# A change to a kernel

A Trainium2 kernel in raw Bass. Each change is traced through the code before it is run; then its result is given, and at the end why.

## The inputs

From the reference program:

~~~python
kernel_name = 'mk_audio_tower_d1_tok_aud1d768_r4_1e7425'
~~~

The reference program's inputs, by name, type and shape:

~~~text
x: float32 [32, 40000]
L0_tok_mel_filters: float32 [40, 51]
L0_tok_dct: float32 [13, 40]
L0_tok_w_proj: float32 [13, 192]
L0_tok_b_proj: float32 [192]
L0_attn_norm1_w: float32 [192]
L0_attn_norm2_w: float32 [192]
L0_attn_wq: float32 [192, 512]
L0_attn_wk: float32 [192, 512]
L0_attn_wv: float32 [192, 192]
L0_attn_wo: float32 [192, 192]
L0_attn_bo: float32 [192]
L0_attn_u_param: float32 [8, 64]
L0_attn_v_param: float32 [8, 64]
L0_attn_w_pos: float32 [8, 64, 32]
L0_attn_w1: float32 [192, 384]
L0_attn_b1: float32 [384]
L0_attn_w2: float32 [384, 192]
L0_attn_b2: float32 [192]
L0_ffn_gate_weight: float32 [16, 192]
L0_ffn_Wg: float32 [16, 768, 192]
L0_ffn_Wu: float32 [16, 768, 192]
L0_ffn_Wd: float32 [16, 192, 768]
L0_ffn_Ws_g: float32 [384, 192]
L0_ffn_Ws_u: float32 [384, 192]
L0_ffn_Ws_d: float32 [192, 384]
~~~

## The kernel

This version passes the check below. Parts that the changes do not touch are left out, as marked.

~~~python
import math
from contextlib import ExitStack
import numpy as np
import concourse.bass as bass
from concourse import mybir
F32 = mybir.dt.float32
ALU = mybir.AluOpType
ACT = mybir.ActivationFunctionType
AX_X = mybir.AxisListType.X
BATCH, AUDIO = 32, 40000
FRAME_LEN, FRAME_STEP = 100, 160
FRAMES = 1 + (AUDIO - FRAME_LEN) // FRAME_STEP
BINS = FRAME_LEN // 2 + 1
MELS, MFCC, D = 40, 13, 192
HEADS, DK = 8, 64
DV = D // HEADS
N_POS = 32
DFF = 2 * D
EPS = 1e-5
TOKENS = BATCH * FRAMES
EXPERTS, TOP_K = 16, 2
CAPACITY = math.ceil(TOKENS / EXPERTS * TOP_K)
F_EXP = 4 * D
F_SH = F_EXP // 2
TP = 125
NT = FRAMES // TP
KD = 96
NK = D // KD
PAIRS = HEADS // 2
RANGE = 125
ND = 2 * RANGE + 1
PITCH = 2 * FRAMES - 1
SLOTS = HEADS + 2
SCALE = 1.0 / math.sqrt(DK)
SROW = D + EXPERTS
EXP_SET = "exp_and_others"
def dft_table():
    n = np.arange(FRAME_LEN, dtype=np.float64)
    window = 0.54 - 0.46 * np.cos(2.0 * np.pi * n / (FRAME_LEN - 1))
    angle = 2.0 * np.pi * np.outer(n, np.arange(BINS)) / FRAME_LEN
    return (np.concatenate([np.cos(angle), np.sin(angle)], 1) * window[:, None]).astype(np.float32)
def basis_table():
    half = N_POS // 2
    rate = np.exp(np.log(np.float32((FRAMES + 1) / 2.0)) / np.float32(half)).astype(np.float32)
    widths = rate ** np.arange(1, half + 1, dtype=np.float32)
    assert widths[-1] < RANGE + 1
    dist = np.arange(-RANGE, RANGE + 1).astype(np.float32)
    inside = (np.abs(dist)[None, :] <= widths[:, None]).astype(np.float32)
    return np.concatenate([inside, np.sign(dist)[None, :] * inside], 0)
def apart(eng, ready, *waits):
    waits = [(s, v if isinstance(v, int) else eng.to_reg(v)) for s, v in waits]
    eng.wait_ge(*ready)
    for s, v in waits:
        if not isinstance(v, int) or v > 0:
            eng.wait_ge(s, v)
def tower(nc, w, hx_d, bias_d, h1_d, xs_d, xnT_d, scT_d, sem, n_batch=BATCH):
    ctx = ExitStack()
    def sb(name, shape, dt=F32):
        return ctx.enter_context(nc.sbuf_tensor("sb_" + name, shape, dt))
    def pb(name, shape):
        return ctx.enter_context(nc.psum_tensor("ps_" + name, shape, F32))
    with ctx:
        ident = sb("ident", [128, 128])
# ... lines 64 to 68 left out
        wk = sb("wk", [KD, NK, HEADS * DK])
# ... lines 70 to 126 left out
        xs = sb("xs", [TP, NT, SROW])
        xnT = sb("xnT", [KD, NK, FRAMES])
        sige = sb("sige", [TP, NT, EXPERTS])
# ... lines 130 to 134 left out
        tps = pb("tps", [128, 512])
        cps = pb("cps", [128, 512])
        w_ld = sem("w_ld")
        READY = (w_ld, W_LOADS)
# ... lines 139 to 143 left out
        t_mm = sem("t_mm")
        t_ev = sem("t_ev")
# ... lines 146 to 162 left out
        c_mm = sem("c_mm")
        c_ev = sem("c_ev")
        c_ch = sem("c_ch")
        c_xb = sem("c_xb")
        d_ch = sem("d_ch")
        c_sg = sem("c_sg")
        c_st = sem("c_st")
        scT_st = sem("scT_st")
        T_USES, C_USES, Q_USES = 5, 8, 14
        T_CHAIN, C_CHAIN, D_CHAIN = 13, 6, 8
        QK_SLOT = {1: 0, 3: 1, 5: 2, 7: 3}
        R_SLOT = {s: s - 2 for s in range(2, 10)}
        T_SLOT = {1: 0, 2: 1, 4: 2, 5: 3}
        QK_USE = [0, 3, 6, 9]
        R_USE = [1, 2, 4, 5, 7, 8, 10, 11]
        V_USE = [12, 13]
        def wait(eng, s, value):
            if not isinstance(value, int) or value > 0:
                eng.wait_ge(s, value)
        def q_freed(eng, b, use):
            wait(eng, q_ev[use % 2], 2 * (Q_USES // 2 * b + use // 2))
        def q_evacuated(eng, b, use):
            wait(eng, q_ev[use % 2], 2 * (Q_USES // 2 * b + use // 2 + 1))
        def rounds(eng, body):
            last = n_batch - 1
            def at(i):
                return [(i - j) if 0 <= i - j <= last else None for j in range(4)]
            head = min(3, n_batch + 3)
            for i in range(head):
                body(*at(i))
            if n_batch > 3:
                with eng.Fori(3, n_batch) as i:
                    body(i, i - 1, i - 2, i - 3)
            for i in range(max(head, n_batch), n_batch + 3):
                body(*at(i))
        def bank2(ps, n, rows):
            return ps[0:rows, 0:2 * n].rearrange("p (t n) -> p t n", t=2)
        block = ctx.enter_context(nc.Block())
        @block.sync
        def _(sp):
# ... lines 203 to 219 left out
            for dst, src in loads:
                sp.dma_start(dst, src).then_inc(w_ld, 16)
            sp.wait_ge(z_set, 1)
            for h in range(HEADS):
                for t in range(NT):
                    sp.dma_start(bias_d[h, t * TP:(t + 1) * TP, :], zeros[:]).then_inc(zero_st, 16)
            def body(bt, bq, bb_, bc):
                for s in range(SLOTS):
                    if bt is not None and s == 0:
                        wait(sp, t_mm, T_USES * bt - 4)
                        sp.dma_start(frames[:], w["frames"][:, bass.ds(bt * FRAMES, FRAMES)]).then_inc(fr_ld, 16)
                    if bt is not None and s == 8:
                        wait(sp, t_ch, T_CHAIN * bt + 11)
                        sp.dma_start(hx_d[bass.ds(bt * FRAMES, FRAMES), :].rearrange("(t p) n -> p t n", p=TP), hx[:]).then_inc(hx_st, 16)
                    if bb_ is not None and s + 2 < HEADS:
                        load_bias(bb_, s + 2)
                    if bq is not None and s in R_SLOT:
                        h = R_SLOT[s]
                        q_evacuated(sp, bq, R_USE[h])
                        wait(sp, bsk_ld[h % 4], 16 * (2 * (bq - 1) + h // 4 + 1))
                        if isinstance(bq, int) and bq == 0 and h == 0:
                            sp.wait_ge(zero_st, 16 * HEADS * NT)
                        dst = bias_d[h, :, FRAMES - 1 - RANGE:FRAMES + RANGE].rearrange("(t p) n -> p t n", p=TP)
                        sp.dma_start(dst, rsb[:, h % 2]).then_inc(r_st[h % 2], 16)
                    if bq is not None and s >= 8:
                        load_bias(bq, s - 8)
                    if bc is not None and s == 9:
                        sl = bass.ds(bc * FRAMES, FRAMES)
                        wait(sp, c_ev, C_USES * bc + 7)
                        wait(sp, c_sg, 2 * bc + 2)
                        sp.dma_start(h1_d[sl, :].rearrange("(t p) n -> p t n", p=TP), h1[:]).then_inc(c_st, 16)
                        sp.dma_start(xnT_d[:, sl].rearrange("(k p) n -> p k n", p=KD), xnT[:]).then_inc(c_st, 16)
                        sp.dma_start(xs_d[sl, :].rearrange("(t p) n -> p t n", p=TP), xs[:]).then_inc(c_st, 16)
                    if bb_ is not None and s == 9:
                        apart(sp, READY, (hx_st, 16 * (bb_ + 1)), (c_xb, bb_))
                        sp.dma_start(hxl[:], hx_d[bass.ds(bb_ * FRAMES, FRAMES), :].rearrange("(t p) n -> p t n", p=TP)).then_inc(hxl_ld, 16)
            def load_bias(b, h):
                wait(sp, r_st[h % 2], 16 * (4 * b + h // 2 + 1))
                wait(sp, s_add, 2 * (HEADS * b + h - 4) + 2)
                base = bias_d[h, 0:1, FRAMES - 1:FRAMES]
                src = bass.AP(base.tensor, base.offset, [[PITCH - 1, TP], [(PITCH - 1) * TP, NT], [1, FRAMES]])
                sp.dma_start(bsk[:, h % 4], src).then_inc(bsk_ld[h % 4], 16)
            rounds(sp, body)
            sp.wait_ge(c_st, 48 * n_batch)
            sp.wait_ge(hx_st, 16 * n_batch)
        @block.gpsimd
        def _(pool):
            g = nc.gpsimd
            g.memset(zeros[:], 0.0).then_inc(z_set, 1)
            g.memset(mfcc[:], 1.0).then_inc(z_set, 1)
            g.memset(kz[:], 0.0).then_inc(z_set, 1)
            g.memset(vz[:], 0.0).then_inc(z_set, 1)
            g.memset(wbz[:], 0.0).then_inc(z_set, 1)
            g.memset(tiny[:], 1e-6).then_inc(z_set, 1)
            g.memset(power[:], -0.5).then_inc(z_set, 1)
            pool.wait_ge(w_ld, W_LOADS)
            pool.wait_ge(z_set, 7)
            def body(bt, bq, bb_, bc):
                for s in range(SLOTS):
                    if bc is not None and s == 0:
                        pool.wait_ge(hxl_ld, 16 * (bc + 1))
                        g.tensor_tensor(hxl[:], hxl[:], bb[:], ALU.add).then_inc(c_hb, 1)
                    if bt is not None and s == 5:
                        pool.wait_ge(t_ch, T_CHAIN * bt + 8)
                        g.tensor_tensor(t_y[:], t_v[:], power[:], ALU.pow).then_inc(t_ch, 1)
                    if bc is not None and s == 1:
                        pool.wait_ge(c_ch, C_CHAIN * bc + 3)
                        g.tensor_tensor(c_y[:], c_v[:], power[:, 0:NT], ALU.pow).then_inc(c_ch, 1)
                        g.tensor_tensor(xb[:], x1[:], hxl[:, :, 0:D], ALU.add).then_inc(c_xb, 1)
                    if bc is not None and s == 6:
                        pool.wait_ge(d_ch, D_CHAIN * bc + 5)
                        g.tensor_tensor(d_y[:], d_v[:], power[:, 0:NT], ALU.pow).then_inc(d_ch, 1)
                    if bc is not None and s == 9:
                        pool.wait_ge(c_ev, C_USES * bc + 8)
                        g.dma_start(scT_d[:, bass.ds(bc * FRAMES, FRAMES)], scT[:]).then_inc(scT_st, 16)
            rounds(pool, body)
            pool.wait_ge(scT_st, 16 * n_batch)
        @block.scalar
        def _(act):
            a = nc.scalar
            a.preload_act_table_set(EXP_SET)
            act.wait_ge(w_ld, W_LOADS)
            act.wait_ge(z_set, 7)
            def body(bt, bq, bb_, bc):
                for s in range(SLOTS):
                    if bb_ is not None and s < HEADS:
                        n = HEADS * bb_ + s
                        for t in range(NT):
                            act.wait_ge(s_add, 2 * n + t + 1)
                            if t == 0:
                                wait(act, pt_mm, n - 1)
                            a.activation(prob[:, s % 2, t], ssb[:, s % 2, t], ACT.Exp, bias=mx[:, s % 2, t:t + 1],
                                         scale=-1.0, accum_out=rs[:, s % 2, t:t + 1]).then_inc(p_exp, 1)
                    if bt is not None and s == 1:
                        act.wait_ge(t_mm, T_USES * bt + 1)
                        a.activation(sq[:], tps[0:2 * BINS, 0:FRAMES], ACT.Square).then_inc(t_ev, 1)
                    if bt is not None and s == 4:
                        act.wait_ge(t_mm, T_USES * bt + 3)
                        a.activation(mfcc[0:MFCC], tps[0:MFCC, 0:FRAMES], ACT.Copy).then_inc(t_ev, 1)
                    if bt is not None and s == 5:
                        act.wait_ge(t_mm, T_USES * bt + 4)
                        wait(act, hx_st, 16 * bt)
                        a.activation(hx[:, :, 0:D], bank2(tps, D, TP), ACT.Copy).then_inc(t_ev, 1)
                    if bq is not None and s in R_SLOT:
                        h = R_SLOT[s]
                        act.wait_ge(q_mm, Q_USES * bq + R_USE[h] + 1)
                        wait(act, r_st[h % 2], 16 * (4 * bq + h // 2))
                        a.activation(rsb[:, h % 2], bank2(qps[R_USE[h] % 2], ND, TP), ACT.Copy).then_inc(q_ev[R_USE[h] % 2], 2)
                    if bq is not None and s in QK_SLOT:
                        p = QK_SLOT[s]
                        act.wait_ge(q_mm, Q_USES * bq + QK_USE[p] + 1)
                        ps = bank2(qps[QK_USE[p] % 2], FRAMES, 128)
                        wait(act, s_mm, HEADS * (bq - 1) + 2 * p + 2)
                        a.activation(qu[:, p], ps[:, 0], ACT.Identity, bias=ucol[:, p:p + 1])
                        a.activation(qv[:, p], ps[:, 0], ACT.Identity, bias=vcol[:, p:p + 1])
                        a.activation(kz[0:64, 2 * p], ps[0:64, 1], ACT.Copy)
                        a.activation(kz[64:128, 2 * p + 1], ps[64:128, 1], ACT.Copy).then_inc(q_ev[QK_USE[p] % 2], 2)
                    if bc is not None and s == 0:
                        b0 = C_CHAIN * bc
                        act.wait_ge(c_ev, C_USES * bc + 1)
                        a.activation(junk[:], x1[:, 0], ACT.Square, accum_out=ss[:, 0:1]).then_inc(c_ch, 1)
                        act.wait_ge(c_ch, b0 + 1)
                        a.activation(junk[:], x1[:, 1], ACT.Square, accum_out=ss[:, 1:2]).then_inc(c_ch, 1)
                    if bt is not None and s == 3:
                        act.wait_ge(t_mm, T_USES * bt + 2)
                        a.activation(logmel[:], tps[0:MELS, 0:FRAMES], ACT.Ln, bias=tiny[:, 0:1]).then_inc(t_ev, 1)
                    if bc is not None and s == 3:
                        act.wait_ge(c_mm, C_USES * bc + 3)
                        ps = bank2(cps, FRAMES, 128)
                        a.activation(gT[:, 0], ps[:, 0], ACT.Gelu, bias=b1[:, 0:1])
                        a.activation(gT[:, 1], ps[:, 1], ACT.Gelu, bias=b1[:, 1:2]).then_inc(c_ev, 1)
                        act.wait_ge(c_mm, C_USES * bc + 4)
                        a.activation(gT[:, 2], ps[:, 0], ACT.Gelu, bias=b1[:, 2:3]).then_inc(c_ev, 1)
                        a.preload_act_table_set(EXP_SET)
                    if bc is not None and s == 8:
                        act.wait_ge(c_mm, C_USES * bc + 7)
                        a.activation(sige[:], cps[0:TP, 0:NT * EXPERTS].rearrange("p (t n) -> p t n", t=NT), ACT.Exp, scale=-1.0).then_inc(c_ev, 1)
            rounds(act, body)
        @block.vector
        def _(dve):
# ... lines 360 to 366 left out
            def body(bt, bq, bb_, bc):
                for s in range(SLOTS):
# ... lines 369 to 433 left out
                    if bc is not None and s == 5:
# ... lines 435 to 437 left out
                        wait(dve, c_st, 48 * bc)
                        v.tensor_tensor(h1[:], bank2(cps, D, TP), xb[:], ALU.add).then_inc(c_ev, 1)
                        dve.wait_ge(c_ev, C_USES * bc + 5)
                        for t in range(NT):
                            v.bn_stats(c_stats[:, t], h1[:, t]).then_inc(d_ch, 1)
                        apart(dve, READY, (d_ch, b0 + 2))
                        for t in range(NT):
                            v.bn_aggr(c_mv[:, t], c_stats[:, t]).then_inc(d_ch, 1)
                        dve.wait_ge(d_ch, b0 + 4)
                        v.tensor_scalar(d_v[:], c_mv[:, :, 1], EPS, None, ALU.add).then_inc(d_ch, 1)
                    if bc is not None and s == 6:
                        b0 = D_CHAIN * bc
                        wait(dve, c_st, 48 * bc)
                        dve.wait_ge(d_ch, b0 + 6)
                        for t in range(NT):
                            v.tensor_scalar(xs[:, t, 0:D], h1[:, t], c_mv[:, t, 0:1], d_y[:, t:t + 1], ALU.subtract, ALU.mult).then_inc(d_ch, 1)
                    if bt is not None and s == 6:
                        b0 = T_CHAIN * bt
                        wait(dve, hx_st, 16 * bt)
                        dve.wait_ge(t_ch, b0 + 9)
                        for t in range(NT):
                            v.tensor_scalar(hx[:, t, D:2 * D], hx[:, t, 0:D], t_mv[:, t, 0:1], t_y[:, t:t + 1], ALU.subtract, ALU.mult).then_inc(t_ch, 1)
                        for t in range(NT):
                            dve.wait_ge(t_ch, b0 + 10 + t)
                            v.tensor_scalar(h1n[:, t], hx[:, t, D:2 * D], t_y[:, NT + t:NT + t + 1], None, ALU.mult).then_inc(t_ch, 1)
                    if bc is not None and s == 7:
                        dve.wait_ge(c_mm, C_USES * bc + 6)
                        v.tensor_copy(xnT[:], bank2(cps, FRAMES, KD)).then_inc(c_ev, 1)
                    if bc is not None and s == 8:
                        dve.wait_ge(c_ev, C_USES * bc + 7)
                        v.tensor_scalar(sige[:], sige[:], 1.0, None, ALU.add).then_inc(c_sg, 1)
                        dve.wait_ge(c_sg, 2 * bc + 1)
                        v.reciprocal(xs[:, :, D:SROW], sige[:]).then_inc(c_sg, 1)
                    if bc is not None and s == 9:
                        dve.wait_ge(c_mm, C_USES * bc + 8)
                        wait(dve, scT_st, 16 * bc)
                        v.tensor_copy(scT[:], cps[0:EXPERTS, 0:FRAMES]).then_inc(c_ev, 1)
                    if bb_ is not None and 1 <= s <= HEADS:
                        n = HEADS * bb_ + s - 1
# ... lines 477 to 481 left out
        def _(pe):
# ... lines 483 to 489 left out
            pe.wait_ge(z_set, 7)
            def transposes(ps, src, s):
                for k in range(NK):
                    for t in range(NT):
                        ins = nc.tensor.transpose(ps[:, k, t * TP:(t + 1) * TP], src[:, t, k * KD:(k + 1) * KD], ident[0:TP, 0:TP])
                ins.then_inc(s, 1)
            def natural(ps, lhsT, rhs, s):
                nk = rhs.shape[1]
                for t in range(NT):
                    for k in range(nk):
                        ins = m(ps[:, t], lhsT[:, k, t * TP:(t + 1) * TP], rhs[:, k], start=k == 0, stop=k == nk - 1)
                ins.then_inc(s, 1)
            def body(bt, bq, bb_, bc):
                for s in range(SLOTS):
# ... lines 504 to 568 left out
                    if bc is not None and s == 7:
                        pe.wait_ge(d_ch, D_CHAIN * bc + D_CHAIN)
                        pe.wait_ge(c_ev, C_USES * bc + 5)
                        transposes(bank2(cps, FRAMES, KD), xs[:, :, 0:D], c_mm)
                    if bc is not None and s == 8:
                        pe.wait_ge(c_ev, C_USES * bc + 6)
                        natural(cps[0:TP, 0:NT * EXPERTS].rearrange("p (t n) -> p t n", t=NT), xnT, gate, c_mm)
                    if bc is not None and s == 9:
                        pe.wait_ge(c_sg, 2 * bc + 2)
                        for t in range(NT):
                            ins = nc.tensor.transpose(cps[0:EXPERTS, t * TP:(t + 1) * TP], xs[:, t, D:SROW], ident[0:TP, 0:TP])
                        ins.then_inc(c_mm, 1)
                    if bb_ is not None and 1 <= s <= HEADS:
                        n = HEADS * bb_ + s - 1
                        pe.wait_ge(p_nrm, 2 * n + 2)
                        wait(pe, pt_ev, n)
                        for j in range(NT):
# ... lines 586 to 605 left out
                    if bt is not None and s == 9:
                        pe.wait_ge(t_ch, T_CHAIN * bt + T_CHAIN)
                        pe.wait_ge(t_ev, T_USES * bt + 4)
                        transposes(bank2(tps, FRAMES, KD), h1n, t_mm)
            rounds(pe, body)
W_LOADS = 16 * (21 + 2 * NT)
BF16 = mybir.dt.bfloat16
I32 = mybir.dt.int32
U32 = mybir.dt.uint32
CHUNK = 500
CHUNKS = TOKENS // CHUNK
CT = CHUNK // TP
MS = F_SH // 128
SPLIT = 128 // EXPERTS
SPAN = TOKENS // SPLIT
BLOCKS = SPAN // TP
SCORE_BITS = 30
LO = 32
def expert_blocks():
    p = np.arange(128)
    return (p[:, None] // SPLIT == p[None, :] // SPLIT).astype(np.float32)
def expert_before():
    p = np.arange(128)
    return expert_blocks() * (p[:, None] < p[None, :]).astype(np.float32)
def shared_and_route(nc, w, h1_d, xnT_d, scT_d, out_d, hi_all, lo_all, sem):
    ctx = ExitStack()
    def sb(name, shape, dt=F32):
        return ctx.enter_context(nc.sbuf_tensor("sh_" + name, shape, dt))
    def pb(name, shape):
        return ctx.enter_context(nc.psum_tensor("shp_" + name, shape, F32))
    with ctx:
        ident = sb("ident", [128, 128])
        wg = sb("wg", [KD, NK, F_SH])
        wu = sb("wu", [KD, NK, F_SH])
        wd = sb("wd", [128, MS, D])
        blocks = sb("blocks", [128, 128])
        before = sb("before", [128, 128])
# ... lines 643 to 660 left out
        gps = [pb(f"g{i}", [128, CHUNK]) for i in range(2)]
        ups = [pb(f"u{i}", [128, CHUNK]) for i in range(2)]
# ... lines 663 to 669 left out
        gu_mm = sem("sh_gu_mm")
        g_ev = sem("sh_g_ev")
        h_ev = sem("sh_h_ev")
# ... lines 673 to 680 left out
        K_CHAIN = 3
        def wait(eng, s, value):
            if not isinstance(value, int) or value > 0:
                eng.wait_ge(s, value)
        def chunks(eng, body):
            for i in range(2):
                body(i, i)
            with eng.Fori(1, CHUNKS // 2) as j:
                for i in range(2):
                    body(2 * j + i, i)
        block = ctx.enter_context(nc.Block())
        @block.sync
        def _(sp):
            sp.dma_start(sc[:], scT_d.rearrange("e (c n) -> (e c) n", n=SPAN)).then_inc(sc_ld, 16)
            for dst, src in ((wg[:], w["WsgT"].rearrange("(k p) n -> p k n", p=KD)),
                             (wu[:], w["WsuT"].rearrange("(k p) n -> p k n", p=KD)),
                             (wd[:], w["WsdT"].rearrange("(k p) n -> p k n", p=128)),
                             (ident[:], w["ident"]), (blocks[:], w["blocks"]), (before[:], w["before"])):
                sp.dma_start(dst, src).then_inc(w_ld, 16)
            def body(c, par):
                wait(sp, y_ev, 2 * (c - 1))
                sp.dma_start(xT[:, par], xnT_d[:, bass.ds(c * CHUNK, CHUNK)].rearrange("(k p) n -> p k n", p=KD)).then_inc(x_ld[par], 16)
                sp.dma_start(res[:, par], h1_d[bass.ds(c * CHUNK, CHUNK), :].rearrange("(t p) n -> p t n", p=TP)).then_inc(x_ld[par], 16)
            chunks(sp, body)
        @block.scalar
        def _(act):
            a = nc.scalar
            def body(c, par):
                for m in range(MS):
                    n = MS * c + m
                    act.wait_ge(gu_mm, 2 * n + 1)
                    wait(act, h_ev, n - 1)
                    a.activation(sg[:, (MS * par + m) % 2], gps[(MS * par + m) % 2][:], ACT.Silu).then_inc(g_ev, 1)
                act.wait_ge(y_ev, 2 * c + 2)
                act.dma_start(out_d[bass.ds(c * CHUNK, CHUNK), :].rearrange("(t p) n -> p t n", p=TP), y[:, par]).then_inc(y_st[par], 16)
            chunks(act, body)
            for i in range(2):
                act.wait_ge(y_st[i], 16 * (CHUNKS // 2))
# ... lines 719 to 726 left out
            def count(k):
                wait(dve, k_ch, K_CHAIN * k)
                v.tensor_tensor(cand[:], thr[:], bit[:], ALU.bitwise_or).then_inc(k_ch, 1)
                dve.wait_ge(k_ch, K_CHAIN * k + 1)
                v.tensor_scalar(hit[:], sc[:], cand[:].bitcast(F32), 0.0, ALU.is_ge, ALU.add, accum_out=cnt[:]).then_inc(k_cnt, 1)
            def update(k):
                dve.wait_ge(k_mm, k + 1)
                v.tensor_scalar(take[:], kps[:], float(CAPACITY), None, ALU.is_ge).then_inc(k_ch, 1)
                dve.wait_ge(k_ch, K_CHAIN * k + 2)
                v.tensor_single_scalar(bit[:], bit[:], 1, ALU.logical_shift_right)
                v.copy_predicated(thr[:], take[:], cand[:]).then_inc(k_ch, 1)
            def gated(c, par, m):
                n = MS * c + m
                dve.wait_ge(gu_mm, 2 * n + 2)
                dve.wait_ge(g_ev, n + 1)
                wait(dve, d_mm, 2 * c)
                v.tensor_tensor(hT[:, m], sg[:, (MS * par + m) % 2], ups[(MS * par + m) % 2][:], ALU.mult).then_inc(h_ev, 1)
            def body(c, par):
                count(2 * c)
                gated(c, par, 0)
                update(2 * c)
                count(2 * c + 1)
                gated(c, par, 1)
                gated(c, par, 2)
                update(2 * c + 1)
                dve.wait_ge(x_ld[par], 32 * ((c - par) // 2 + 1) if isinstance(c, int) else 16 * (c - par) + 32)
                wait(dve, y_st[par], 16 * (c // 2) if isinstance(c, int) else 8 * (c - par))
                for i in range(2):
                    dve.wait_ge(d_mm, 2 * c + i + 1)
                    v.tensor_tensor(y[:, par, 2 * i:2 * i + 2], dps[i][:], res[:, par, 2 * i:2 * i + 2], ALU.add).then_inc(y_ev, 1)
# ... lines 757 to 759 left out
            def then(ins):
                step[0] += 1
                ins.then_inc(r_ch, 1)
                dve.wait_ge(r_ch, step[0])
# ... lines 764 to 786 left out
        def _(pe):
            m_ = nc.tensor.matmul
            pe.wait_ge(w_ld, 96)
            def tally(k):
                pe.wait_ge(k_cnt, k + 1)
                m_(kps[:], blocks[:], cnt[:], start=True, stop=True).then_inc(k_mm, 1)
            def body(c, par):
                pe.wait_ge(x_ld[par], 32 * ((c - par) // 2 + 1) if isinstance(c, int) else 16 * (c - par) + 32)
                for m in range(MS):
                    n = MS * c + m
                    b = (MS * par + m) % 2
                    for ps, wt, s in ((gps[b], wg, g_ev), (ups[b], wu, h_ev)):
                        wait(pe, s, n - 1)
                        for k in range(NK):
                            ins = m_(ps[:], wt[:, k, m * 128:(m + 1) * 128], xT[:, par, k], start=k == 0, stop=k == NK - 1)
                        ins.then_inc(gu_mm, 1)
                    if m == 0:
                        tally(2 * c)
                tally(2 * c + 1)
                pe.wait_ge(h_ev, MS * (c + 1))
                for i in range(2):
                    wait(pe, y_ev, 2 * (c - 1) + i + 1)
                    for t in range(2):
                        for m in range(MS):
                            ins = m_(dps[i][:, t], hT[:, m, (2 * i + t) * TP:(2 * i + t + 1) * TP], wd[:, m], start=m == 0, stop=m == MS - 1)
                    ins.then_inc(d_mm, 1)
            chunks(pe, body)
            pe.wait_ge(r_ch, 1)
            m_(kps[:], blocks[:], cnt[:], start=True, stop=True).then_inc(r_mm, 1)
            pe.wait_ge(r_ch, 4)
            m_(kps[:], before[:], run[:, SPAN - 1:SPAN], start=True, stop=True).then_inc(r_mm, 1)
            pe.wait_ge(r_ch, 8)
            m_(kps[:], before[:], run[:, SPAN - 1:SPAN], start=True, stop=True).then_inc(r_mm, 1)
            for i in range(2):
                pe.wait_ge(r_ch, 11 + i)
                for j in range(BLOCKS // 2):
                    b = i * (BLOCKS // 2) + j
                    ins = nc.tensor.transpose(pps[:, j], run[:, b * TP:(b + 1) * TP], ident[:])
                ins.then_inc(r_mm, 1)
def experts(nc, w, xs_d, idx_d, out_d, hi_all, lo_all, sem, n_exp=EXPERTS):
    ctx = ExitStack()
    def sb(name, shape, dt=F32):
        return ctx.enter_context(nc.sbuf_tensor("ex_" + name, shape, dt))
    def pb(name, shape):
        return ctx.enter_context(nc.psum_tensor("exp_" + name, shape, F32))
    CAP_T = CAPACITY // TP
    ME = F_EXP // 128
    HALF = CAPACITY // 2
    HT = HALF // TP
    with ctx:
        ident = sb("ident", [128, 128])
        iota = sb("iota", [TP, LO])
        row = sb("row", [TP, 1])
        tile = sb("tile", [TP, BLOCKS * SPLIT])
        wg = sb("wg", [KD, NK, F_EXP])
        wu = sb("wu", [KD, NK, F_EXP])
        wd = sb("wd", [128, ME, D])
        one_hi = sb("one_hi", [TP, BLOCKS, SPLIT, LO], BF16)
        one_lo = sb("one_lo", [TP, BLOCKS, SPLIT, LO], BF16)
        val = sb("val", [TP, BLOCKS * SPLIT, 2, LO], BF16)
        lst = sb("lst", [LO, LO])
        lsti = sb("lsti", [LO, LO], U32)
        idxg = sb("idxg", [TP, CAP_T], U32)
        idxs = sb("idxs", [TP, CAP_T], U32)
        xg = sb("xg", [TP, CAP_T, SROW])
        gsc = sb("gsc", [TP, CAP_T])
        xgT = sb("xgT", [KD, NK, CAPACITY])
        sg = sb("sg", [128, 2, HALF])
        hT = sb("hT", [128, ME, CAPACITY])
        y = sb("y", [TP, CAP_T, D])
        gps = [pb(f"g{i}", [128, HALF]) for i in range(2)]
        ups = [pb(f"u{i}", [128, HALF]) for i in range(2)]
        dps = [pb(f"d{i}", [TP, 2, D]) for i in range(2)]
        tps = pb("t", [KD, HT, TP])
        lps = pb("l", [LO, 2 * LO])
        c_ld = sem("ex_c_ld")
        wgu_ld = sem("ex_wgu_ld")
        wd_ld = sem("ex_wd_ld")
        hot = sem("ex_hot")
        l_mm = sem("ex_l_mm")
        l_ev = sem("ex_l_ev")
        l_st = sem("ex_l_st")
        ig_ld = sem("ex_ig_ld")
        is_ld = sem("ex_is_ld")
        gat = sem("ex_gat")
        t_mm = sem("ex_t_mm")
        t_ev = sem("ex_t_ev")
        sc_ev = sem("ex_sc_ev")
        gu_mm = sem("ex_gu_mm")
        g_ev = sem("ex_g_ev")
        h_ev = sem("ex_h_ev")
        d_mm = sem("ex_d_mm")
        y_ev = sem("ex_y_ev")
        sca = sem("ex_sca")
        UNITS = 2 * ME
        TR = NK * 2
        DN = CAP_T // 2
        HOT = 4
        def wait(eng, s, value):
            if not isinstance(value, int) or value > 0:
                eng.wait_ge(s, value)
        def turns(eng, body):
            body(0, True, True)
            with eng.Fori(1, n_exp - 2) as e:
                body(e, True, True)
            body(n_exp - 2, True, False)
            body(n_exp - 1, False, False)
        block = ctx.enter_context(nc.Block())
        @block.sync
        def _(sp):
            for dst, src in ((ident[:], w["ident"]), (iota[:], w["iota"]), (row[:], w["row"]), (tile[:], w["tile"])):
                sp.dma_start(dst, src).then_inc(c_ld, 16)
            def load_gu(e):
                wait(sp, gu_mm, 2 * UNITS * e)
                for dst, src in ((wg, w["WgT"]), (wu, w["WuT"])):
                    sp.dma_start(dst[:], src[bass.ds(e, 1)].rearrange("a (k p) n -> p (a k) n", p=KD)).then_inc(wgu_ld, 16)
            def load_d(e):
                wait(sp, d_mm, DN * e)
                sp.dma_start(wd[:], w["WdT"][bass.ds(e, 1)].rearrange("a (k p) n -> p (a k) n", p=128)).then_inc(wd_ld, 16)
            def store_list(e):
                wait(sp, l_ev, 2 * e + 2)
                sp.dma_start(idx_d[bass.ds(e, 1), :].rearrange("a (p n) -> p (a n)", n=LO), lsti[:]).then_inc(l_st, 16)
            def load_idx(dst, s, e):
                wait(sp, l_st, 16 * (e + 1))
                sp.dma_start(dst[:], idx_d[bass.ds(e, 1), 0:CAPACITY].rearrange("a (p t) -> p (a t)", t=CAP_T)).then_inc(s, 16)
            load_gu(0)
            load_d(0)
            store_list(0)
            load_idx(idxg, ig_ld, 0)
            store_list(1)
            def body(e, more, lists):
                wait(sp, sca, 16 * CAP_T * e)
                load_idx(idxs, is_ld, e)
                if more:
                    wait(sp, gat, 16 * CAP_T * (e + 1))
                    load_idx(idxg, ig_ld, e + 1)
                if lists:
                    store_list(e + 2)
                if more:
                    load_gu(e + 1)
                    load_d(e + 1)
            turns(sp, body)
        @block.gpsimd
        def _(pool):
            g = nc.gpsimd
            last = pool.to_reg(TOKENS - 1)
            def gather(e):
                apart(pool, (c_ld, 64), (ig_ld, 16 * (e + 1)), (t_mm, TR * e), (sc_ev, e))
                for t in range(CAP_T):
                    g.indirect_dma_start(xg[:, t], None, xs_d[:, :], bass.IndirectOffsetOnAxis(idxg[:, t:t + 1], 0),
                                         bounds_check=last).then_inc(gat, 16)
            gather(0)
            def body(e, more, lists):
                if more:
                    gather(e + 1)
                for t in range(CAP_T):
                    apart(pool, (c_ld, 64), *[(is_ld, 16 * (e + 1))] * (t == 0), *[(y_ev, DN * e + t // 2 + 1)] * (t % 2 == 0),
                               (sca, 16 * (CAP_T * e + t)))
                    g.indirect_dma_start(out_d[:, :], bass.IndirectOffsetOnAxis(idxs[:, t:t + 1], 0), y[:, t], None,
                                         bounds_check=last, compute_op=ALU.add).then_inc(sca, 16)
            turns(pool, body)
            pool.wait_ge(sca, 16 * CAP_T * n_exp)
        @block.scalar
        def _(act):
            a = nc.scalar
            def body(e, more, lists):
                for n in range(UNITS):
                    act.wait_ge(gu_mm, 2 * (UNITS * e + n) + 1)
                    wait(act, h_ev, UNITS * e + n - 1)
                    a.activation(sg[:, n % 2], gps[n % 2][:], ACT.Silu).then_inc(g_ev, 1)
            turns(act, body)
        @block.vector
        def _(dve):
            v = nc.vector
            dve.wait_ge(c_ld, 64)
            def one_hots(e):
                shape = [TP, BLOCKS, SPLIT, LO]
                wait(dve, l_mm, e)
                own = bass.ds(e * SPLIT, SPLIT)
                io = iota[:].rearrange("p (a b n) -> p a b n", a=1, b=1).to_broadcast(shape)
                v.tensor_tensor(one_hi[:], hi_all[:, :, own].rearrange("p a (b n) -> p a b n", n=1).to_broadcast(shape), io, ALU.is_equal).then_inc(hot, 1)
                v.tensor_tensor(one_lo[:], lo_all[:, :, own].rearrange("p a (b n) -> p a b n", n=1).to_broadcast(shape), io, ALU.is_equal).then_inc(hot, 1)
                dve.wait_ge(hot, HOT * e + 2)
                flat = one_lo[:].rearrange("p a b n -> p (a b) n")
                v.tensor_scalar(val[:, :, 0], flat, row[:, 0:1], None, ALU.mult).then_inc(hot, 1)
                v.tensor_tensor(val[:, :, 1], flat, tile[:].rearrange("p (a n) -> p a n", n=1).to_broadcast([TP, BLOCKS * SPLIT, LO]), ALU.mult).then_inc(hot, 1)
            def list_out(e):
                dve.wait_ge(l_mm, e + 1)
                wait(dve, l_st, 16 * e)
                v.tensor_copy(lst[:], lps[:, 0:LO]).then_inc(l_ev, 1)
                dve.wait_ge(l_ev, 2 * e + 1)
                v.scalar_tensor_tensor(out=lsti[:], in0=lps[:, LO:2 * LO], scalar=float(TP), in1=lst[:], op0=ALU.mult, op1=ALU.add).then_inc(l_ev, 1)
            def rows_in(e, j):
                dve.wait_ge(t_mm, TR * e + j + 1)
                k, half = j % NK, j // NK
                v.tensor_copy(xgT[:, k, half * HALF:(half + 1) * HALF].rearrange("p (t n) -> p t n", n=TP), tps[:]).then_inc(t_ev, 1)
            def scores_in(e):
                dve.wait_ge(gat, 16 * CAP_T * (e + 1))
                wait(dve, y_ev, DN * e)
                v.tensor_copy(gsc[:], xg[:, :, bass.ds(D + e, 1)].rearrange("p t n -> p (t n)")).then_inc(sc_ev, 1)
            one_hots(0)
            list_out(0)
            one_hots(1)
            list_out(1)
            for j in range(TR):
                rows_in(0, j)
            scores_in(0)
            def body(e, more, lists):
                for n in range(UNITS):
                    dve.wait_ge(gu_mm, 2 * (UNITS * e + n) + 2)
                    dve.wait_ge(g_ev, UNITS * e + n + 1)
                    wait(dve, d_mm, DN * e)
                    m, half = n % ME, n // ME
                    v.tensor_tensor(hT[:, m, half * HALF:(half + 1) * HALF], sg[:, n % 2], ups[n % 2][:], ALU.mult).then_inc(h_ev, 1)
                    if lists and n == 2:
                        one_hots(e + 2)
                for j in range(DN):
                    if more:
                        rows_in(e + 1, j)
                    if j == 0:
                        dve.wait_ge(sc_ev, e + 1)
                        wait(dve, sca, 16 * CAP_T * e)
                    dve.wait_ge(d_mm, DN * e + j + 1)
                    for i in range(2):
                        t = 2 * j + i
                        ins = v.tensor_scalar(y[:, t], dps[j % 2][:, i], gsc[:, t:t + 1], None, ALU.mult)
                    ins.then_inc(y_ev, 1)
                if more:
                    dve.wait_ge(y_ev, DN * (e + 1))
                    scores_in(e + 1)
                if lists:
                    list_out(e + 2)
            turns(dve, body)
        @block.tensor
        def _(pe):
            m_ = nc.tensor.matmul
            pe.wait_ge(c_ld, 64)
            def list_mm(e):
                pe.wait_ge(hot, HOT * (e + 1))
                wait(pe, l_ev, 2 * e)
                for b in range(BLOCKS):
                    for c in range(SPLIT):
                        n = b * SPLIT + c
                        ins = m_(lps[:], one_hi[:, b, c], val[:, n].rearrange("p a n -> p (a n)"), start=n == 0, stop=n == BLOCKS * SPLIT - 1)
                ins.then_inc(l_mm, 1)
            def rows_T(e, j):
                k, half = j % NK, j // NK
                if j == 0:
                    pe.wait_ge(gat, 16 * CAP_T * (e + 1))
                wait(pe, t_ev, TR * e + j)
                for t in range(HT):
                    ins = nc.tensor.transpose(tps[:, t], xg[:, half * HT + t, k * KD:(k + 1) * KD], ident[0:TP, 0:TP])
                ins.then_inc(t_mm, 1)
            list_mm(0)
            list_mm(1)
            for j in range(TR):
                rows_T(0, j)
            def body(e, more, lists):
                pe.wait_ge(wgu_ld, 32 * (e + 1))
                pe.wait_ge(t_ev, TR * (e + 1))
                for n in range(UNITS):
                    m, half = n % ME, n // ME
                    for ps, wt, s in ((gps, wg, g_ev), (ups, wu, h_ev)):
                        wait(pe, s, UNITS * e + n - 1)
                        for k in range(NK):
                            ins = m_(ps[n % 2][:], wt[:, k, m * 128:(m + 1) * 128], xgT[:, k, half * HALF:(half + 1) * HALF], start=k == 0, stop=k == NK - 1)
                        ins.then_inc(gu_mm, 1)
                pe.wait_ge(wd_ld, 16 * (e + 1))
                for j in range(DN):
                    if more:
                        rows_T(e + 1, j)
                    if j == 0:
                        pe.wait_ge(h_ev, UNITS * (e + 1))
                    wait(pe, y_ev, DN * e + j - 1)
                    for i in range(2):
                        t = 2 * j + i
                        for m in range(ME):
                            ins = m_(dps[j % 2][:, i], hT[:, m, t * TP:(t + 1) * TP], wd[:, m], start=m == 0, stop=m == ME - 1)
                    ins.then_inc(d_mm, 1)
                if lists:
                    list_mm(e + 2)
            turns(pe, body)
def audio_tower(nc, w, out_d):
    def scratch(name, shape, dt=F32):
        return nc.dram_tensor(name, shape, dt, kind="Internal").ap()
# ... lines 1072 to 1078 left out
    with ExitStack() as ctx:
        def sem(name):
            return ctx.enter_context(nc.semaphore(name))
        tower(nc, w, hx_d, bias_d, h1_d, xs_d, xnT_d, scT_d, sem)
        hi_all = ctx.enter_context(nc.sbuf_tensor("hi_all", [TP, BLOCKS, 128], I32))
        lo_all = ctx.enter_context(nc.sbuf_tensor("lo_all", [TP, BLOCKS, 128], I32))
        shared_and_route(nc, w, h1_d, xnT_d, scT_d, out_d, hi_all, lo_all, sem)
        experts(nc, w, xs_d, idx_d, out_d, hi_all, lo_all, sem)
def constants():
    block, part = np.divmod(np.arange(BLOCKS * SPLIT), SPLIT)
    return {
        "ident": np.eye(128, dtype=np.float32), "dft": dft_table(), "basis": basis_table(),
        "blocks": expert_blocks(), "before": expert_before(),
        "iota": np.tile(np.arange(LO, dtype=np.float32), (TP, 1)),
        "row": np.arange(TP, dtype=np.float32)[:, None],
        "tile": np.tile((part * BLOCKS + block).astype(np.float32), (TP, 1)),
    }
# ... lines 1096 to 1113 left out
def kernel(**inputs):
    import concourse.bacc as bacc
    from concourse.bass_utils import run_bass_kernel_spmd
    nc = bacc.Bacc("TRN2", target_bir_lowering=False, num_devices=1)
    arrays = {k: np.ascontiguousarray(v) for k, v in {**layout(inputs), **constants()}.items()}
    w = {k: nc.dram_tensor(k, v.shape, mybir.dt.from_np(v.dtype), kind="ExternalInput").ap() for k, v in arrays.items()}
    out_d = nc.dram_tensor("out", (TOKENS, D), F32, kind="ExternalOutput").ap()
    audio_tower(nc, w, out_d)
    r = run_bass_kernel_spmd(nc, [arrays], core_ids=[0])
    return r.results[0]["out"].reshape(BATCH, FRAMES, D)
~~~

## The check

Each version is built for the chip and then run in the instruction-level simulator with its race detector on. The run must end, and the outputs must be finite and agree with the reference within bounds. A version can fail by a data race, a semaphore race, a deadlock, NaN or inf, wrong values, a read of memory that it has not written, or a refusal by the build. The simulator fills memory that was never written with NaN and refuses most reads of bytes that still belong to an earlier tile.

## Change 1, to the kernel above

~~~diff
--- before.py
+++ after.py
@@ -32,7 +32,7 @@
 PITCH = 2 * FRAMES - 1
 SLOTS = HEADS + 2
 SCALE = 1.0 / math.sqrt(DK)
-SROW = D + EXPERTS
+SROW = 2 * 128 + EXPERTS
 EXP_SET = "exp_and_others"
 def dft_table():
     n = np.arange(FRAME_LEN, dtype=np.float64)
@@ -166,6 +166,7 @@
         c_xb = sem("c_xb")
         d_ch = sem("d_ch")
         c_sg = sem("c_sg")
+        x_dup = sem("x_dup")
         c_st = sem("c_st")
         scT_st = sem("scT_st")
         T_USES, C_USES, Q_USES = 5, 8, 14
@@ -247,6 +248,7 @@
                         sl = bass.ds(bc * FRAMES, FRAMES)
                         wait(sp, c_ev, C_USES * bc + 7)
                         wait(sp, c_sg, 2 * bc + 2)
+                        wait(sp, x_dup, bc + 1)
                         sp.dma_start(h1_d[sl, :].rearrange("(t p) n -> p t n", p=TP), h1[:]).then_inc(c_st, 16)
                         sp.dma_start(xnT_d[:, sl].rearrange("(k p) n -> p k n", p=KD), xnT[:]).then_inc(c_st, 16)
                         sp.dma_start(xs_d[sl, :].rearrange("(t p) n -> p t n", p=TP), xs[:]).then_inc(c_st, 16)
@@ -289,6 +291,8 @@
                     if bc is not None and s == 6:
                         pool.wait_ge(d_ch, D_CHAIN * bc + 5)
                         g.tensor_tensor(d_y[:], d_v[:], power[:, 0:NT], ALU.pow).then_inc(d_ch, 1)
+                        apart(pool, READY, (d_ch, D_CHAIN * bc + D_CHAIN))
+                        g.tensor_copy(xs[:, :, D:256], xs[:, :, 128:D]).then_inc(x_dup, 1)
                     if bc is not None and s == 9:
                         pool.wait_ge(c_ev, C_USES * bc + 8)
                         g.dma_start(scT_d[:, bass.ds(bc * FRAMES, FRAMES)], scT[:]).then_inc(scT_st, 16)
@@ -467,7 +471,7 @@
                         dve.wait_ge(c_ev, C_USES * bc + 7)
                         v.tensor_scalar(sige[:], sige[:], 1.0, None, ALU.add).then_inc(c_sg, 1)
                         dve.wait_ge(c_sg, 2 * bc + 1)
-                        v.reciprocal(xs[:, :, D:SROW], sige[:]).then_inc(c_sg, 1)
+                        v.reciprocal(xs[:, :, 256:SROW], sige[:]).then_inc(c_sg, 1)
                     if bc is not None and s == 9:
                         dve.wait_ge(c_mm, C_USES * bc + 8)
                         wait(dve, scT_st, 16 * bc)
@@ -576,7 +580,7 @@
                     if bc is not None and s == 9:
                         pe.wait_ge(c_sg, 2 * bc + 2)
                         for t in range(NT):
-                            ins = nc.tensor.transpose(cps[0:EXPERTS, t * TP:(t + 1) * TP], xs[:, t, D:SROW], ident[0:TP, 0:TP])
+                            ins = nc.tensor.transpose(cps[0:EXPERTS, t * TP:(t + 1) * TP], xs[:, t, 256:SROW], ident[0:TP, 0:TP])
                         ins.then_inc(c_mm, 1)
                     if bb_ is not None and 1 <= s <= HEADS:
                         n = HEADS * bb_ + s - 1
@@ -610,6 +614,7 @@
             rounds(pe, body)
 W_LOADS = 16 * (21 + 2 * NT)
 BF16 = mybir.dt.bfloat16
+F32R = mybir.dt.float32r
 I32 = mybir.dt.int32
 U32 = mybir.dt.uint32
 CHUNK = 500
@@ -838,8 +843,8 @@
         iota = sb("iota", [TP, LO])
         row = sb("row", [TP, 1])
         tile = sb("tile", [TP, BLOCKS * SPLIT])
-        wg = sb("wg", [KD, NK, F_EXP])
-        wu = sb("wu", [KD, NK, F_EXP])
+        wraw = sb("wraw", [128, 2, 2, F_EXP])
+        wsp = sb("wsp", [128, 2, 3, F_EXP], F32R)
         wd = sb("wd", [128, ME, D])
         one_hi = sb("one_hi", [TP, BLOCKS, SPLIT, LO], BF16)
         one_lo = sb("one_lo", [TP, BLOCKS, SPLIT, LO], BF16)
@@ -850,17 +855,20 @@
         idxs = sb("idxs", [TP, CAP_T], U32)
         xg = sb("xg", [TP, CAP_T, SROW])
         gsc = sb("gsc", [TP, CAP_T])
-        xgT = sb("xgT", [KD, NK, CAPACITY])
+        xsp = sb("xsp", [128, 2, 2, CAPACITY], F32R)
         sg = sb("sg", [128, 2, HALF])
         hT = sb("hT", [128, ME, CAPACITY])
         y = sb("y", [TP, CAP_T, D])
         gps = [pb(f"g{i}", [128, HALF]) for i in range(2)]
         ups = [pb(f"u{i}", [128, HALF]) for i in range(2)]
         dps = [pb(f"d{i}", [TP, 2, D]) for i in range(2)]
-        tps = pb("t", [KD, HT, TP])
+        tps = pb("t", [128, HT, TP])
         lps = pb("l", [LO, 2 * LO])
         c_ld = sem("ex_c_ld")
         wgu_ld = sem("ex_wgu_ld")
+        w_hi = sem("ex_w_hi")
+        w_lo = sem("ex_w_lo")
+        t_hi = sem("ex_t_hi")
         wd_ld = sem("ex_wd_ld")
         hot = sem("ex_hot")
         l_mm = sem("ex_l_mm")
@@ -879,7 +887,8 @@
         y_ev = sem("ex_y_ev")
         sca = sem("ex_sca")
         UNITS = 2 * ME
-        TR = NK * 2
+        TR = 2 * 2
+        WSP = 2 * 2
         DN = CAP_T // 2
         HOT = 4
         def wait(eng, s, value):
@@ -897,9 +906,12 @@
             for dst, src in ((ident[:], w["ident"]), (iota[:], w["iota"]), (row[:], w["row"]), (tile[:], w["tile"])):
                 sp.dma_start(dst, src).then_inc(c_ld, 16)
             def load_gu(e):
-                wait(sp, gu_mm, 2 * UNITS * e)
-                for dst, src in ((wg, w["WgT"]), (wu, w["WuT"])):
-                    sp.dma_start(dst[:], src[bass.ds(e, 1)].rearrange("a (k p) n -> p (a k) n", p=KD)).then_inc(wgu_ld, 16)
+                wait(sp, w_lo, WSP * e)
+                for i, src in enumerate((w["WgT"], w["WuT"])):
+                    one = src[bass.ds(e, 1)].rearrange("a d n -> d (a n)")
+                    sp.dma_start(wraw[:, i, 0], one[0:128]).then_inc(wgu_ld, 16)
+                    for half in range(2):
+                        sp.dma_start(wraw[half * 64:half * 64 + 64, i, 1], one[128:D]).then_inc(wgu_ld, 16)
             def load_d(e):
                 wait(sp, d_mm, DN * e)
                 sp.dma_start(wd[:], w["WdT"][bass.ds(e, 1)].rearrange("a (k p) n -> p (a k) n", p=128)).then_inc(wd_ld, 16)
@@ -915,6 +927,8 @@
             load_idx(idxg, ig_ld, 0)
             store_list(1)
             def body(e, more, lists):
+                if more:
+                    load_gu(e + 1)
                 wait(sp, sca, 16 * CAP_T * e)
                 load_idx(idxs, is_ld, e)
                 if more:
@@ -923,7 +937,6 @@
                 if lists:
                     store_list(e + 2)
                 if more:
-                    load_gu(e + 1)
                     load_d(e + 1)
             turns(sp, body)
         @block.gpsimd
@@ -949,11 +962,29 @@
         @block.scalar
         def _(act):
             a = nc.scalar
+            def weights_high(e):
+                act.wait_ge(wgu_ld, 96 * (e + 1))
+                wait(act, gu_mm, 2 * UNITS * e)
+                for i in range(2):
+                    a.activation(wsp[:, i, 0], wraw[:, i, 0], ACT.Copy).then_inc(w_hi, 1)
+                    a.activation(wsp[:, i, 2], wraw[:, i, 1], ACT.Copy).then_inc(w_hi, 1)
+            def rows_high(e, j):
+                act.wait_ge(t_mm, TR * e + j + 1)
+                k, half = j % 2, j // 2
+                a.activation(xsp[:, 0, k, half * HALF:(half + 1) * HALF], tps[:].rearrange("p t n -> p (t n)"), ACT.Copy).then_inc(t_hi, 1)
+            weights_high(0)
+            for j in range(TR):
+                rows_high(0, j)
             def body(e, more, lists):
                 for n in range(UNITS):
                     act.wait_ge(gu_mm, 2 * (UNITS * e + n) + 1)
                     wait(act, h_ev, UNITS * e + n - 1)
                     a.activation(sg[:, n % 2], gps[n % 2][:], ACT.Silu).then_inc(g_ev, 1)
+                if more:
+                    for j in range(TR):
+                        rows_high(e + 1, j)
+                        if j == 0:
+                            weights_high(e + 1)
             turns(act, body)
         @block.vector
         def _(dve):
@@ -978,17 +1009,25 @@
                 v.scalar_tensor_tensor(out=lsti[:], in0=lps[:, LO:2 * LO], scalar=float(TP), in1=lst[:], op0=ALU.mult, op1=ALU.add).then_inc(l_ev, 1)
             def rows_in(e, j):
                 dve.wait_ge(t_mm, TR * e + j + 1)
-                k, half = j % NK, j // NK
-                v.tensor_copy(xgT[:, k, half * HALF:(half + 1) * HALF].rearrange("p (t n) -> p t n", n=TP), tps[:]).then_inc(t_ev, 1)
+                k, half = j % 2, j // 2
+                dve.wait_ge(t_hi, TR * e + j + 1)
+                part = slice(half * HALF, (half + 1) * HALF)
+                v.tensor_tensor(xsp[:, 1, k, part], tps[:].rearrange("p t n -> p (t n)"), xsp[:, 0, k, part].bitcast(F32), ALU.subtract).then_inc(t_ev, 1)
+            def weights_low(e, j):
+                i, k = j // 2, j % 2
+                dve.wait_ge(w_hi, WSP * e + j + 1)
+                half = slice(0, 128) if k == 0 else slice(64, 128)
+                v.tensor_tensor(wsp[half, i, 1 + k], wraw[half, i, k], wsp[half, i, 2 * k].bitcast(F32), ALU.subtract).then_inc(w_lo, 1)
             def scores_in(e):
                 dve.wait_ge(gat, 16 * CAP_T * (e + 1))
                 wait(dve, y_ev, DN * e)
-                v.tensor_copy(gsc[:], xg[:, :, bass.ds(D + e, 1)].rearrange("p t n -> p (t n)")).then_inc(sc_ev, 1)
+                v.tensor_copy(gsc[:], xg[:, :, bass.ds(2 * 128 + e, 1)].rearrange("p t n -> p (t n)")).then_inc(sc_ev, 1)
             one_hots(0)
             list_out(0)
             one_hots(1)
             list_out(1)
             for j in range(TR):
+                weights_low(0, j)
                 rows_in(0, j)
             scores_in(0)
             def body(e, more, lists):
@@ -1003,6 +1042,7 @@
                 for j in range(DN):
                     if more:
                         rows_in(e + 1, j)
+                        weights_low(e + 1, j)
                     if j == 0:
                         dve.wait_ge(sc_ev, e + 1)
                         wait(dve, sca, 16 * CAP_T * e)
@@ -1030,26 +1070,26 @@
                         ins = m_(lps[:], one_hi[:, b, c], val[:, n].rearrange("p a n -> p (a n)"), start=n == 0, stop=n == BLOCKS * SPLIT - 1)
                 ins.then_inc(l_mm, 1)
             def rows_T(e, j):
-                k, half = j % NK, j // NK
+                k, half = j % 2, j // 2
                 if j == 0:
                     pe.wait_ge(gat, 16 * CAP_T * (e + 1))
                 wait(pe, t_ev, TR * e + j)
                 for t in range(HT):
-                    ins = nc.tensor.transpose(tps[:, t], xg[:, half * HT + t, k * KD:(k + 1) * KD], ident[0:TP, 0:TP])
+                    ins = nc.tensor.transpose(tps[:, t], xg[:, half * HT + t, k * 128:(k + 1) * 128], ident[0:TP, 0:TP])
                 ins.then_inc(t_mm, 1)
             list_mm(0)
             list_mm(1)
             for j in range(TR):
                 rows_T(0, j)
             def body(e, more, lists):
-                pe.wait_ge(wgu_ld, 32 * (e + 1))
+                pe.wait_ge(w_lo, WSP * (e + 1))
                 pe.wait_ge(t_ev, TR * (e + 1))
                 for n in range(UNITS):
                     m, half = n % ME, n // ME
-                    for ps, wt, s in ((gps, wg, g_ev), (ups, wu, h_ev)):
+                    for i, (ps, s) in enumerate(((gps, g_ev), (ups, h_ev))):
                         wait(pe, s, UNITS * e + n - 1)
-                        for k in range(NK):
-                            ins = m_(ps[n % 2][:], wt[:, k, m * 128:(m + 1) * 128], xgT[:, k, half * HALF:(half + 1) * HALF], start=k == 0, stop=k == NK - 1)
+                        for k, (wk, xp, xk) in enumerate(((0, 0, 0), (1, 0, 0), (0, 1, 0), (2, 0, 1), (2, 1, 1))):
+                            ins = m_(ps[n % 2][:], wsp[:, i, wk, m * 128:(m + 1) * 128], xsp[:, xp, xk, half * HALF:(half + 1) * HALF], start=k == 0, stop=k == 4)
                         ins.then_inc(gu_mm, 1)
                 pe.wait_ge(wd_ld, 16 * (e + 1))
                 for j in range(DN):
~~~

### Trace

1. Hunks in order.
   - `SROW` goes from 208 to 272 floats, so `xs`, `xg` and the `xs_d` rows widen.
   - New semaphore `x_dup`; sync waits `bc + 1` on it before the three stores.
   - GpSimd copies `xs[:, :, 128:D]` into `xs[:, :, D:256]`. The sigmoid columns move to `256:SROW`, both in the reciprocal and in the score transpose.
   - `F32R` is defined. In `experts`, `wg`/`wu` become `wraw` (F32) and `wsp` (F32R), `xgT` becomes `xsp`, and `tps` gets 128 partitions.
   - New semaphores `w_hi`, `w_lo`, `t_hi`. `TR` = 4 (value unchanged), `WSP` = 4.
   - `load_gu` makes six DMAs, waits on `w_lo`, and moves to the head of the sync body.
   - ACT gains `weights_high` and `rows_high`. DVE gains `weights_low`, and `rows_in` now subtracts. PE uses transposes of 128 columns and five matmuls per group.

2. Constants: FRAMES 250, NT 2, TOKENS 8000, CAPACITY 1000, CAP_T 8, HALF 500, HT 4, F_EXP 768, ME 6, UNITS 12, DN 4.
   Bytes per partition for the large `experts` tensors: wraw 12288, wsp 18432, wd 4608, one-hots 8192, val 8192, xg 8704, xsp 16000, sg 4000, hT 24000, y 6144. With hi_all/lo_all (8192) and small ones the total is near 120 KB, well under about 208 KiB.
   PSUM: gps 2, ups 2, dps 2, tps 1 (2000 bytes), lps 1, so 8 banks. In the tower `xs` grows by 640 bytes; that total cannot be formed.

3. Is `xs` complete before it is stored? `d_ch` per batch: bn_stats 2, bn_aggr 4, add 5, pow 6, the two `xs` writes 8. The copy waits `D_CHAIN * bc + D_CHAIN`, that is 8, 16, ..., 256 for bc = 0, 1, 31. Columns 0:192 come from DVE, 192:256 from GpSimd, 256:272 from the reciprocal. Sync waits `c_sg` 2bc+2 and `x_dup` bc+1, so no unwritten column reaches `xs_d`. The `xs_d` declaration is left out (audio_tower).

4. Can the copy race with the previous batch's store? DVE passes `wait(dve, c_st, 48 * bc)` before writing `xs`, and the copy follows through `d_ch`. Next batch's DVE write over 128:192 waits for a store that itself waited `x_dup`. The copy and the reciprocal write disjoint columns, and PE reads 0:192 and 256:272, neither of which the copy writes. Source and destination share partitions, so no Q7 core needs another's bytes.

5. Could GpSimd stall the tower? At s=6 it supplies increment 6 first, then waits for 8; DVE needs only 6 for its two writes. The s=5 `t_ch` pow was issued earlier, so DVE's s=6 bt branch has its 9. No cycle.

6. Arithmetic of the split. xg columns 128:256 hold features 128..191 twice, so `xsp[:, :, 1]` has them in both partition halves. `wraw[..., 1]` is loaded twice likewise. Slot 0 is high of rows 0:128 and slot 1 its low part; slot 2 is high in partitions 0:64 and low in 64:128, after `wsp[half, i, 1 + k]` with k=1 subtracts in place. The five products are w0·xh0, w1·xh0, w0·xl0, w2·xh1, w2·xl1. Only low·low of the first 128 rows is dropped. Indices agree: `2 * k` reads slots 0 and 2, `1 + k` writes slots 1 and 2.

7. Operands: the transpose takes [125,128] with a 125 identity to [128,125]; `tps` matches. Matmul reads 128 partitions, writes 500 fp32, 2000 bytes, one bank, both operands F32R. The low-row subtract has one PSUM and one SBUF input. The low-weight subtract has two SBUF inputs, both starting at 0 or both at 64, so the VectorE quadrant hang in the Trainium skill cannot arise. How the builder rounds F32R is not stated by the Trainium skill; the writers all target F32R tiles.

8. Loads: one call gives 2·3·16 = 96 on `wgu_ld`; ACT waits `96 * (e + 1)`. Does a later load fill that count early? `load_gu(e)` waits `w_lo` 4e, reached only after `weights_low(e-1)`, which follows `weights_high(e-1)` and its wait. So neither counts nor `wraw` bytes overlap.

9. `wsp` reuse: `weights_high(e)` waits `gu_mm` 24e, all matmuls of e-1. PE waited `w_lo` 4e before those, so DVE's old in-place writes are ordered too. `w_hi` rises in order (i,k) = (0,0), (0,1), (1,0), (1,1), matching `WSP * e + j + 1` with `i, k = j // 2, j % 2`.

10. `xsp` reuse: ACT's own loop ends on `gu_mm` 24e+23, which omits the last `ups` group reading `xsp`. Does `rows_high(e+1, 0)` overwrite under it? It waits `t_mm` 4(e+1)+1, raised by a transpose issued after that group; the Trainium skill's TensorE page says matmuls start and complete in program order. That closes it.

11. `tps`: ACT reads first, DVE waits `t_hi` before reading, PE's next transposes wait `t_ev`. Bank accesses of three engines are strictly serial, so the PSUM collision the Trainium skill warns of has no opening.

12. Deadlock, prologue: sync issues load_gu(0), the list stores and idxg; GpSimd gathers 0. ACT does weights_high(0), then rows_high(0,0). DVE does weights_low(0,0), rows_in(0,0), and so on; `w_lo` reaches 4. Sync body(0) then passes `load_gu(1)`. No earlier step needs anything after it.

13. Deadlock, middle e=5: sync's `load_gu(6)` waits `w_lo` 24, from DVE body(4). That needs `gather(5)`, whose idxg came in sync body(4), and load_gu(5), also body(4). DVE body(4) needs scatters through expert 3 only; idxs(3) came in body(3). In body(5) ACT finishes Silu, does rows_high(6,0) on PE's transpose, then weights_high(6) on `gu_mm` 144 and `wgu_ld` 672, already issued. DVE order rows_in(6,0), weights_low(6,0), rows_in(6,1) matches ACT's order. Last: body(14) prepares 15 with more=True; body(15) does nothing new.

14. `load_d` still waits `d_mm` and now follows only `store_list`; PE waits `wd_ld`. `scores_in` reads column 256+e, where the reciprocal landed.

15. Weighing: nothing found fails. The riskiest access is ACT's overwrite of `xsp`, closed by `act.wait_ge(t_mm, TR * e + j + 1)`. The remaining risk is F32R handling and unseen tower space. The forecast is a pass.

Verdict before the run: it passes the check (chance of passing: 80 in 100).

### Result

The version passed the check.

## Why change 1 passed

A near version deadlocked:

~~~text
DeadlockException: Deadlock detected!
simulate(): machine quiescent with 41 timeline(s) still parked — deadlock:
  core 0 I-3821: parked on SemWait { wait: SyncWait { sync_type: semaphore, id: 164, ant_name: Some("ex_l_ev"), wait_mode: sem_ge_imm, wait_value: Some(6), wait_reg: None }, receive_overhead_ns: 0 }
  core 0 I-3940: parked on SemWait { wait: SyncWait { sync_type: semaphore, id: 176, ant_name: Some("ex_y_ev"), wait_mode: sem_ge_imm, wait_value: Some(1), wait_reg: None }, receive_overhead_ns: 8 }
[cut]
~~~

From that version to this one:

~~~diff
--- before.py
+++ after.py
@@ -292,5 +292,5 @@
                         pool.wait_ge(d_ch, D_CHAIN * bc + 5)
                         g.tensor_tensor(d_y[:], d_v[:], power[:, 0:NT], ALU.pow).then_inc(d_ch, 1)
-                        pool.wait_ge(d_ch, D_CHAIN * bc + D_CHAIN)
+                        apart(pool, READY, (d_ch, D_CHAIN * bc + D_CHAIN))
                         g.tensor_copy(xs[:, :, D:256], xs[:, :, 128:D]).then_inc(x_dup, 1)
                     if bc is not None and s == 9:
@@ -928,4 +928,6 @@
             store_list(1)
             def body(e, more, lists):
+                if more:
+                    load_gu(e + 1)
                 wait(sp, sca, 16 * CAP_T * e)
                 load_idx(idxs, is_ld, e)
@@ -936,5 +938,4 @@
                     store_list(e + 2)
                 if more:
-                    load_gu(e + 1)
                     load_d(e + 1)
             turns(sp, body)
~~~

The weak point is where sync issues `load_gu(e + 1)`. The new code consumes it within expert e's turn: ACT's `weights_high(e + 1)` waits `wgu_ld`, DVE's `weights_low(e + 1, j)` waits `w_hi`, and DVE reaches `list_out(e + 2)` only after that loop. `store_list(e + 2)` waits for that `list_out`.

In the near version `load_gu(e + 1)` stood behind `store_list(e + 2)`, closing the ring. For e = 0, `store_list(2)` waits `l_ev` 6, the wait of I-3821. DVE sits in `weights_low(1, 0)` before its first `y` write, so the first scatter never sees `y_ev` 1, the wait of I-3940. The message names no engines; that mapping is likely, read from the code.

The line that keeps it right is `load_gu(e + 1)` under `if more:` at the body's head. Its only gate, `wait(sp, w_lo, WSP * e)`, is met by the previous turn, or by the prologue for expert 1.

Before change 1 the same late order was safe: only PE, in the next turn, waited on that load. The other differing line, `apart(pool, READY, ...)`, keeps the same `d_ch` wait; both printed waits lie past the tower. The rule, in-order waits per engine with no cycle, comes from the code, and the message shows the stall.

On a chip. No chip run of this version is shown, and a pass in the simulator leaves that open.

The trace in hindsight. The forecast was right. Step 13 decided it: it finds the `load_gu(6)` gate met by turn 4, and `wgu_ld` 672 "already issued" when ACT needs it. It does not name the ring through `store_list(e + 2)` and `list_out(e + 2)`, so the reason for the move stays unstated.

False: step 2, "`xs` grows by 640 bytes": 64 more columns × 2 × 4 bytes is 512. Step 14, `load_d` "now follows only `store_list`": on the queue it also follows `load_gu`, the `sca` wait and the `load_idx` calls.

The pass settles, for build and simulator, the doubts over F32R and tower space. Steps 2, 3 and 5 touch left-out lines.

To carry over. When a change makes an engine consume a prefetched load one turn earlier, check that the queue issuing the load has no wait ahead of it that needs that consumer's later work, here `store_list(e + 2)` ahead of `load_gu(e + 1)`.
